# A change to a kernel

A Trainium2 kernel in raw Bass. Each change is traced through the code before it is run; then its result is given, and at the end why.

## The inputs

From the reference program:

~~~python
kernel_name = 'mk_adaln_d1_jaxref_r4_3edea1'
~~~

The reference program's inputs, by name, type and shape:

~~~text
L0_attn_x: float32 [8, 1024, 256]
L0_attn_Wq: float32 [256, 256]
L0_attn_bq: float32 [256]
L0_attn_Wk: float32 [256, 256]
L0_attn_bk: float32 [256]
L0_attn_Wv: float32 [256, 256]
L0_attn_bv: float32 [256]
L0_attn_Wp: float32 [256, 256]
L0_attn_bp: float32 [256]
L0_ffn_wqkv: float32 [2, 256, 1536]
L0_ffn_q_scale: float32 [2, 64]
L0_ffn_k_scale: float32 [2, 64]
L0_ffn_wo: float32 [2, 512, 256]
L0_ffn_ln_g: float32 [2, 256]
L0_ffn_ln_b: float32 [2, 256]
L0_ffn_w1: float32 [2, 256, 1364]
L0_ffn_b1: float32 [2, 1364]
L0_ffn_w2: float32 [2, 682, 256]
L0_ffn_b2: float32 [2, 256]
L0_c: float32 [8, 256]
L0_wmod: float32 [256, 1536]
~~~

## The kernel

This version passes the check below. Parts that the changes do not touch are left out, as marked.

~~~python
from contextlib import ExitStack
import numpy as np
import concourse.bass as bass
from concourse import mybir
F32 = mybir.dt.float32
F32R = mybir.dt.float32r
BF16 = mybir.dt.bfloat16
I32 = mybir.dt.int32
ALU = mybir.AluOpType
ACT = mybir.ActivationFunctionType
AX = mybir.AxisListType
P = 128
B, T, C = 8, 1024, 256
TB = T // P
CK = C // P
# ... lines 16 to 49 left out
    def __init__(self, nc, ctx):
        self.nc, self.ctx, self.all, self.signals = nc, ctx, [], []
# ... lines 52 to 54 left out
def prime(nc, signals):
    with nc.Block() as block:
        @block.sync
        def _(sp):
            for s in signals[0::NENG]:
                sp.sem_inc(s.sem, s.at(0, 0))
        @block.gpsimd
        def _(pool):
            for s in signals[1::NENG]:
                pool.sem_inc(s.sem, s.at(0, 0))
        @block.scalar
        def _(act):
            for s in signals[2::NENG]:
                act.sem_inc(s.sem, s.at(0, 0))
        @block.tensor
        def _(pe):
            for s in signals[3::NENG]:
                pe.sem_inc(s.sem, s.at(0, 0))
        @block.vector
        def _(dve):
            for s in signals[4::NENG]:
                dve.sem_inc(s.sem, s.at(0, 0))
class Signal:
    def __init__(self, sems, nc, name, per, by=1):
        self.sem, self.per, self.by, self.seen = sems.enter_context(nc.semaphore(name)), per, by, 0
        sems.signals.append(self)
    def at(self, i, n):
        return i * (self.per * self.by) + ((self.per + n) * self.by + 1)
    def before(self, i, n):
        return self.at(i, n - self.per)
class Chain(Signal):
    def start(self, eng, i):
        self.eng, self.i, self.seen = eng, i, 0
# ... lines 88 to 99 left out
    chain.step(eng.scalar_tensor_tensor(out=tmp, in0=tmp, scalar=-0.5, in1=v, op0=ALU.mult, op1=ALU.mult))
    return eng.scalar_tensor_tensor(out=y, in0=tmp, scalar=1.5, in1=y, op0=ALU.add, op1=ALU.mult)
# ... lines 102 to 119 left out
        exp_done = sems.enter_context(nc.semaphore("m_exp_done"))
# ... lines 121 to 125 left out
        stored = sems.enter_context(nc.semaphore("m_stored"))
# ... lines 127 to 202 left out
MATRICES = (0, CK, 1, CK + 1)
# ... lines 204 to 223 left out
    closing = [x for g, n in later_groups for x in step_fills(g, n, 0, "closing")]
# ... lines 225 to 227 left out
ORDERS = fill_orders()
SLOT_OF = {what: n % NSLOT for n, (what, _) in enumerate(ORDERS["body"])}
# ... lines 230 to 232 left out
    for what, _ in sorted(ORDERS["body"], key=lambda x: groups_first(x[0]) if x[0][0] in "su" else (0, ())):
# ... lines 234 to 237 left out
COUNT_OF, FILLS_OF = fill_counts()
def fills_before():
    before = {}
    for mode, order in ORDERS.items():
        last = {} if mode == "lead" else {SLOT_OF[what]: (what, at - 1) for what, at in ORDERS["body"]}
        for what, at in order:
# ... lines 244 to 246 left out
FILL_BEFORE = fills_before()
# ... lines 248 to 251 left out
        sig = lambda name, per, by=1: Signal(sems, nc, name, per, by)
        plain = lambda name: sems.enter_context(nc.semaphore(name))
# ... lines 254 to 283 left out
        e_t = sb("a_e_t", [P, 2, 4, 512])
# ... lines 285 to 295 left out
        const_made = plain("a_const_made")
        hi_split = plain("a_w_hi_split")
        lo_split = plain("a_w_lo_split")
# ... lines 299 to 309 left out
        full = {key: sig(f"a_{key[0]}_full{key[1]}", n) for key, n in FILLS_OF.items()}
        read = {key: sig(f"a_{key[0]}_read{key[1]}", n) for key, n in FILLS_OF.items()}
# ... lines 312 to 330 left out
        gated = sig("a_gated", 4)
# ... lines 332 to 340 left out
        f_stored = sig("a_f_stored", 1, 16)
# ... lines 342 to 366 left out
        rows_of = lambda dram, i: dram[i].rearrange("(t p) c -> p t c", p=P)
# ... lines 368 to 646 left out
                def read_of(what, a):
                    _, _, back, k = slot_of(what)
                    pe.wait_ge(back.sem, back.at(a, k + 1))
# ... lines 650 to 740 left out
                def meet_values(g, n, a):
                    half, s = STEPS1[n]
                    lo = max(512 * half, P * s) - 512 * half
                    for pair in range(2):
                        read_of(("s", g, n, pair), a)
                    if g == 0 and s % 2 == 0 and s >= 4 * half:
                        read_of(("v", s // 2), a)
                    if s == 0:
                        pe.wait_ge(out_read.sem, out_read.at(a, 2 * g + half))
                    for h in range(4):
                        mm = pe.matmul(outp[32 * h:32 * h + VW, lo:512], v_t[:, s, 4 * g + h, :],
                                       e_t[:, (g * NSTEP + n) % 2, h, 0:512 - lo],
                                       start=(s == 0), stop=(s == 4 * half + 3))
                    mm.then_inc(values_met.sem, 1)
# ... lines 755 to 1009 left out
NWIN = T // WIN
PAIRS = H2 // 2
NPP = NWIN * PAIRS
INNER = H2 * D2
HID = C * 4 * 2 // 3
HK = -(-HID // P)
# ... lines 1016 to 1019 left out
UNIT = 2
UT = UNIT * WIN
NU = NWIN // UNIT
FIRST = -6
TURN_LAG = 3
MEET_LAG = TURN_LAG + 1
OUT_LAG = MEET_LAG + 1
E_RING = TURN_LAG + 1
# ... lines 1028 to 1031 left out
    return [(0, w), (1, w - 1)] if w % K_RING == 0 else [(0, w - 1), (1, w)]
# ... lines 1033 to 1040 stand in the diff
    freqs = np.arange(T, dtype=f)[:, None] * (f(1.0) / f(10000.0) ** (half / f(D2)))[None, :]
# ... lines 1042 to 1045 left out
    rows = np.stack([cos * scale, sin * scale, cos / scale, sin / scale]).astype(f)
# ... lines 1047 to 1071 stand in the diff
        if pp % PAIRS == PAIRS - 1 and 0 <= (pp + 1) // PAIRS < NWIN:
            slots["t"].append(("kT", (pp + 1) // PAIRS))
# ... lines 1074 to 1078 left out
        for piece, u, m in sorted(MLP_AT.get(pp, ()), key=lambda x: x[0] == "hT"):
# ... lines 1080 to 1084 left out
        if 0 <= pp - MEET_LAG < NPP and (pp - MEET_LAG) % PAIRS == 0:
            slots["ot"].append(("oT", (pp - MEET_LAG) // PAIRS))
        if 0 <= pp - OUT_LAG < NPP and (pp - OUT_LAG) % PAIRS == PAIRS - 1:
# ... lines 1088 to 1093 stand in the diff
                final):
    with ExitStack() as ctx:
        sb = lambda name, shape, dt=F32: ctx.enter_context(nc.sbuf_tensor(f"{pre}_{name}", shape, dt))
        ps = lambda name, shape, dt=F32: ctx.enter_context(nc.psum_tensor(f"{pre}_{name}", shape, dt))
        sig = lambda name, per, by=1: Signal(sems, nc, f"{pre}_{name}", per, by)
        plain = lambda name: sems.enter_context(nc.semaphore(f"{pre}_{name}"))
        part = lambda name, shape: [sb(f"{name}_{x}", shape, F32R) for x in ("hi", "lo")]
        wqkv_p = part("wqkv", [P, CK, 3 * INNER])
        wo_p = part("wo", [P, PAIRS, C])
# ... lines 1103 to 1113 left out
        fl = sb("fl", [P, TB, C])
        fr = sb("fr", [P, TB, C])
        x1_l = sb("x1_l", [P, UNIT, C]) if final else None
        hs = sb("hs", [P, TB, P])
# ... lines 1118 to 1132 left out
        total = sb("total", [P, NPP, 2])
        share = sb("share", [P, NPP, 2])
        e = sb("e", [P, E_RING, 2, 2 * WIN])
        e_t = sb("e_t", [P, 2, 4, WIN])
        o_p = part("o", [P, PAIRS, WIN])
# ... lines 1138 to 1144 left out
        h_t = part("h_t", [P, CK, UT])
# ... lines 1146 to 1150 left out
        full = {n: sig(f"full_{n}", sum(1 for f in fills if f[0] != "oT")) for n, fills in FILLS.items()}
        read = {n: sig(f"read_{n}", len(fills)) for n, fills in FILLS.items()}
        const_made = plain("const_made")
        stage_zero = plain("stage_zero")
        raw_loaded = [plain(f"raw_loaded{n}") for n in range(7)]
        hi_split = plain("hi_split")
        lo_split = plain("lo_split")
        small_loaded = plain("small_loaded")
        tab_loaded = plain("tab_loaded")
        tab_made = plain("tab_made")
        f_loaded = [sig(f"f_loaded{half}", 2, 16) for half in range(2)]
        gate_loaded = sig("gate_loaded", 1, 16)
        x1_loaded = sig("x1_loaded", NU, 16)
        f_hi = sig("f_hi", 4)
# ... lines 1165 to 1172 left out
        rotated = sig("rotated", NWIN)
        exp_done = sig("exp_done", NPP)
        q_hi = sig("q_hi", NWIN)
        k_hi = sig("k_hi", NWIN)
        share_done = sig("share_done", NPP)
        e_done = sig("e_done", NPP)
        pairs_met = sig("pairs_met", NPP)
        o_hi = sig("o_hi", NWIN)
        shifted = sig("shifted", 2 * NWIN - 1, 16)
        normed = sig("normed", NU)
        h_ready = sig("h_ready", 2 * NU)
        h_hi = sig("h_hi", NU)
        h_lo = sig("h_lo", NU)
        gelu_done = sig("gelu_done", HK * NU)
        multiplied = sig("multiplied", 2 * NU)
        hid_hi = sig("hid_hi", 2 * NU)
        hid_lo = sig("hid_lo", 2 * NU)
        b2_added = sig("b2_added", NU)
        gated = sig("gated", NU)
        finished = sig("finished", NU)
        f_stored = [sig(f"f_stored{u}", 1, 16) for u in range(NU)]
# ... lines 1194 to 1197 left out
        def loop(eng, body):
            if turns == 1:
                body(0)
            else:
                with eng.Fori(0, turns) as i:
                    body(i)
# ... lines 1204 to 1209 stand in the diff
        w1_raw = [x[:, 0:2 * HPAD].rearrange("p (a n) -> p a n", a=2) for x in (fr_flat, ag_flat)]
# ... lines 1211 to 1214 left out
        pieces = [(wqkv_raw[n], wqkv_p[0][:, n, :], wqkv_p[1][:, n, :]) for n in range(CK)]
        pieces += [(w1_raw[n], w1_p[0][:, n, :, :], w1_p[1][:, n, :, :]) for n in range(CK)]
        pieces += [(w2_tail, w2_p[0][:, HK - 1, :], w2_p[1][:, HK - 1, :]),
                   (wo_raw, wo_p[0][:, :, :], wo_p[1][:, :, :]),
                   (w2_raw, w2_p[0][:, 0:HK - 1, :], w2_p[1][:, 0:HK - 1, :])]
        W1_PIECE, TAIL_PIECE = CK, 2 * CK
# ... lines 1221 to 1227 stand in the diff
                sp.dma_start(wqkv_raw[n], wqkv[n * P:(n + 1) * P, :]).then_inc(raw_loaded[n], 16)
            for u in range(NU // 2):
                sp.dma_start(fl[:, blocks_of(u), :], rows_of(f_in, 0, u)).then_inc(f_loaded[u // 2].sem, 16)
# ... lines 1231 to 1237 left out
            sp.dma_start(w2_tail[0:HLAST, :], w2[(HK - 1) * P:HID, :]).then_inc(raw_loaded[TAIL_PIECE], 16)
            sp.dma_start(wo_raw, wo.rearrange("(k p) c -> p k c", p=P)).then_inc(raw_loaded[TAIL_PIECE + 1], 16)
            sp.dma_start(w2_raw, w2[0:(HK - 1) * P, :].rearrange("(k p) c -> p k c", p=P))\
              .then_inc(raw_loaded[TAIL_PIECE + 2], 16)
# ... lines 1242 to 1249 stand in the diff
                for a in range(2):
# ... lines 1251 to 1253 left out
                                 .rearrange("(p m) -> p m", m=1)).then_inc(small_loaded, 16)
# ... lines 1255 to 1297 stand in the diff
                pool.memset(raw[:, :, HID:HPAD], 0.0).then_inc(stage_zero, 1)
            pool.memset(fr[:, TB - UNIT:TB, :], 0.0).then_inc(stage_zero, 1)
            pool.memset(hs[:, :, :], 0.0).then_inc(stage_zero, 1)
# ... lines 1301 to 1308 left out
            pool.affine_select(out=ident[:, :], in_=ident[:, :], compare_op=ALU.not_equal, fill=1.0, base=0,
                               pattern=[[-1, P]], channel_multiplier=1).then_inc(const_made, 1)
            m = mask[:, :, :].rearrange("p a (b n) -> p (a b) n", b=2)
            pool.affine_select(out=m[:, 0:4:3, :], in_=m[:, 0:4:3, :], compare_op=ALU.is_ge, fill=MASKED,
                               base=0, pattern=[[0, 2], [1, WIN]], channel_multiplier=-1).then_inc(const_made, 1)
# ... lines 1314 to 1319 stand in the diff
# ... lines 1320 to 1327 left out
            def body(i, closing=False):
# ... lines 1329 to 1333 left out
                def scale_k(w):
                    pool.wait_ge(summed_parts.sem, summed_parts.at(i, 2 * w + 2))
                    pool.wait_ge(inv_done.sem, inv_done.at(i, w + 1))
# ... lines 1337 to 1345 stand in the diff
                def piece_of_mlp(piece, u, m):
# ... lines 1347 to 1354 left out
# ... lines 1355 to 1361 stand in the diff
                        name, n, _ = FILL_AT[(piece, u, m)]
# ... lines 1363 to 1375 stand in the diff
                        if 0 <= pp - 1 < NPP:
# ... lines 1377 to 1383 left out
        def _(act):
# ... lines 1385 to 1387 left out
            act.wait_ge(const_made, n_const - 1)
# ... lines 1389 to 1397 stand in the diff
                    if what == "v":
                        if w >= 3:
                            act.wait_ge(pairs_met.sem, pairs_met.at(i, PAIRS * (w - 1)))
# ... lines 1401 to 1423 left out
                def exponentials(pp):
# ... lines 1425 to 1431 left out
                    ins.then_inc(exp_done.sem, 1)
                def inverse_root(done, k, seeded, out, src, log):
# ... lines 1434 to 1444 stand in the diff
                    if piece == "moments":
                        inverse_root(var_done, u + 2, rstd_seeded, rstd[:, :], var[:, :], var_log[:, :])
                    elif piece == "hT":
                        act.wait_ge(h_ready.sem, h_ready.at(i, 2 * (u + 2)))
                        act.activation(h_t[0][:, :, :], h_scaled[:, :, :], ACT.Copy).then_inc(h_hi.sem, 1)
# ... lines 1450 to 1456 stand in the diff
                        if m == HK - 1:
                            act.preload_act_table_set("natural_log_exp_and_others")
# ... lines 1459 to 1467 stand in the diff
                            for c in range(CK):
                                src, _ = wait_full(("fT", half, c))
                                act.activation(turned[0][:, c, 1 + 512 * half:513 + 512 * half], src[:, :], ACT.Copy)\
                                    .then_inc(f_hi.sem, 1)
# ... lines 1472 to 1477 stand in the diff
# ... lines 1478 to 1499 left out
                    for x in pieces_at(pp, closing):
                        if x[0] != "moments":
# ... lines 1502 to 1512 stand in the diff
                eng.activation(dst, src, ACT.Copy).then_inc(read[name].sem, 1)
            loop(act, body)
        @block.tensor
        def _(pe):
            pe.wait_ge(const_made, n_const - 1)
            def body(i, closing=False):
                def fill(what):
# ... lines 1520 to 1528 stand in the diff
                    return mm
                def turn_f(half):
                    pe.wait_ge(f_loaded[half].sem, f_loaded[half].at(i, 2))
# ... lines 1532 to 1560 left out
                def scores(pp):
# ... lines 1562 to 1566 left out
                    for j, (a, b) in enumerate(((0, 0), (1, 0), (0, 1))):
                        for hh, (slot, done) in enumerate(to):
                            rows = slice(D2 * hh, D2 * (hh + 1))
                            mm = pe.matmul(slot[:, lo:2 * WIN], q_p[a][rows, w % 2, p, :],
                                           k_p[b][rows, p, key_slots(w), :],
# ... lines 1572 to 1579 stand in the diff
                            at = (2 * hh + b) * WIN
# ... lines 1581 to 1592 stand in the diff
                            mm = pe.matmul(bank["ot"][D2 * hh:D2 * (hh + 1), p * WIN:(p + 1) * WIN],
# ... lines 1594 to 1601 stand in the diff
                                   p == 0, p == PAIRS - 1)
                    mm.then_inc(done, 1)
                def piece_of_mlp(piece, u, m):
                    if piece == "hT":
                        pe.wait_ge(normed.sem, normed.at(i, u + 2))
                        slot, done = fill((piece, u, m))
                        for c in range(CK):
                            for t in range(UNIT):
                                at = c * UT + t * P
# ... lines 1611 to 1618 stand in the diff
# ... lines 1619 to 1622 left out
                    elif piece == "w2":
                        slot, done = fill((piece, u, m))
# ... lines 1625 to 1640 stand in the diff
# ... lines 1641 to 1651 left out
                        if pp % PAIRS == 3 and 0 <= (pp + 1) // PAIRS < NWIN:
# ... lines 1653 to 1658 stand in the diff
        @block.vector
        def _(dve):
            for n, (raw, hi, lo) in enumerate(pieces):
                dve.wait_ge(hi_split, n + 1)
                dve.tensor_tensor(lo, raw, hi.bitcast(F32), ALU.subtract).then_inc(lo_split, 1)
            dve.wait_ge(const_made, n_const - 1)
# ... lines 1665 to 1673 stand in the diff
# ... lines 1674 to 1701 left out
                        dve.wait_ge(full["et"].sem, full["et"].at(i, k + 1))
# ... lines 1703 to 1719 left out
                def key_lo(w):
                    src, back = wait_full(("kT", w))
                    dve.wait_ge(k_hi.sem, k_hi.at(i, w + 1))
# ... lines 1723 to 1730 stand in the diff
                    if pp >= 2:
                        dve.wait_ge(pairs_met.sem, pairs_met.at(i, pp - 1))
                    lo = 1 if pp < PAIRS else 0
                    dve.tensor_copy(e_t[:, pp % 2, :, :].rearrange("p (h b) t -> p h b t", h=2)[:, :, lo:, :],
                                    src[:, :].rearrange("p (h b t) -> p h b t", h=2, b=2)[:, :, lo:, :])\
                        .then_inc(back, 1)
                def split_f(half):
                    for c in range(CK):
                        dve.wait_ge(f_hi.sem, f_hi.at(i, CK * half + c + 1))
                        name, _, _ = FILL_AT[("fT", half, c)]
# ... lines 1741 to 1762 stand in the diff
# ... lines 1763 to 1777 left out
                def piece_of_mlp(piece, u, m):
# ... lines 1779 to 1782 left out
                    elif piece == "hT":
                        src, back = wait_full((piece, u, m))
# ... lines 1785 to 1788 left out
# ... lines 1789 to 1797 stand in the diff
                            name, n, _ = FILL_AT[(piece, u, m)]
                            dve.wait_ge(read[name].sem, read[name].at(i, n + 1))
                            dve.sem_inc(multiplied.sem, 1)
                    elif piece == "w2":
                        src, back = wait_full((piece, u, m))
# ... lines 1803 to 1809 left out
                def late_pieces(pp):
# ... lines 1811 to 1817 stand in the diff
                        if pp == FIRST:
# ... lines 1819 to 1824 stand in the diff
                            shares(pp - 1)
                        if pp == 0:
                            dve.memset(var_tmp[:, 0:1], 0.0)
                        if 0 <= pp < NPP:
# ... lines 1829 to 1836 stand in the diff
# ... lines 1837 to 1842 left out
                    if not closing:
# ... lines 1844 to 1849 left out
                        if 0 <= pp - OUT_LAG < NPP and (pp - OUT_LAG) % PAIRS == PAIRS - 1:
# ... lines 1851 to 1858 stand in the diff
_INS = (["L0_attn_x", "L0_c", "L0_wmod"] + ["L0_attn_W" + n for n in "qkvp"] + ["L0_attn_b" + n for n in "qkvp"]
        + ["L0_ffn_" + n for n in ("wqkv", "q_scale", "k_scale", "wo", "ln_g", "ln_b", "w1", "b1", "w2", "b2")])
DEPTH = 2
def stage(nc, program, *args):
    with ExitStack() as ctx:
        sems = Semaphores(nc, ctx)
        program(nc, sems, *args)
        clear(nc, sems.all)
def build(nc, ins, tables, out, turns=B):
# ... lines 1868 to 1879 left out
        final = layer == DEPTH - 1
# ... lines 1881 to 1897 left out
~~~

## The check

Each version is built for the chip and then run in the instruction-level simulator with its race detector on. The run must end, and the outputs must be finite and agree with the reference within bounds. A version can fail by a data race, a semaphore race, a deadlock, NaN or inf, wrong values, a read of memory that it has not written, or a refusal by the build. The simulator fills memory that was never written with NaN and refuses most reads of bytes that still belong to an earlier tile.

## Change 1, to the kernel above

~~~diff
--- before.py
+++ after.py
@@ -1033,8 +1033,10 @@
 def key_slots(w):
     slots = [u % K_RING for _, u in key_blocks(w)]
     return slice(slots[0], slots[-1] + 1, max(slots[-1] - slots[0], 1))
-STEPS = NPP + OUT_LAG
-F_LATER = FIRST + 3
+SPAN = NPP - FIRST
+F_LATER = 2
+def carried(pp):
+    return pp + SPAN if pp + SPAN < NPP + OUT_LAG else None
 def rotary_tables():
     f = np.float32
     half = np.arange(0, D2, 2, dtype=f)
@@ -1047,25 +1049,34 @@
     return np.ascontiguousarray(rows.reshape(4, NWIN, P, D2).transpose(0, 2, 1, 3)).reshape(4, T, D2)
 def plan_mlp():
     plan = {}
-    put = lambda step, *piece: plan.setdefault(step, []).append(piece)
-    for u, s in ((-1, FIRST), (0, 13), (1, 21), (2, 29)):
+    put = lambda step, piece, u, m: plan.setdefault(step if step < NPP else step - SPAN, [])\
+        .append((piece, u if step < NPP else u - NU, m))
+    for u, s in ((-1, 1), (0, 13), (1, 21), (2, 29)):
         put(s, "moments", u, None)
         put(s + 1, "norm", u, None)
         put(s + 2, "hT", u, None)
         for m in range(HK):
             put(s + 3, "ag", u, m)
         put(s + 4, "product", u, None)
-        put(s + 5 + int(u < 0), "w2", u, None)
-    assert max(plan) < STEPS and sum(len(x) for x in plan.values()) == NU * (5 + HK)
+        put(s + 5, "w2", u, None)
+    assert max(plan) < NPP and sum(len(x) for x in plan.values()) == NU * (5 + HK)
     return plan
 MLP_AT = plan_mlp()
 def plan_fills():
     slots = {name: [] for name in ("p", "t", "s0", "s1", "et", "ot", "m0", "m1")}
     n_m = 0
-    for pp in range(FIRST, STEPS):
+    for pp in range(FIRST, NPP):
         if pp in (FIRST, F_LATER):
-            slots["et"].append(("fT", int(pp == F_LATER), 0))
-            slots["ot"].append(("fT", int(pp == F_LATER), 1))
+            for c, name in enumerate(("et", "ot") if pp == F_LATER else ("s0", "s1")):
+                slots[name].append(("fT", int(pp == F_LATER), c))
+        late = carried(pp)
+        if late is not None:
+            if late - TURN_LAG < NPP:
+                slots["et"].append(("et", late - TURN_LAG))
+            if late - MEET_LAG < NPP and (late - MEET_LAG) % PAIRS == 0:
+                slots["ot"].append(("oT", (late - MEET_LAG) // PAIRS))
+            if (late - OUT_LAG) % PAIRS == PAIRS - 1:
+                slots["t"].append(("wo", (late - OUT_LAG) // PAIRS))
         for what, step in (("q", -6), ("k", -5), ("v", 0)):
             if (pp - step) % PAIRS == 0 and 0 <= (pp - step) // PAIRS < NWIN:
                 slots["p"].append((what, (pp - step) // PAIRS))
@@ -1088,6 +1099,7 @@
             slots["t"].append(("wo", (pp - OUT_LAG) // PAIRS))
     return slots
 FILLS = plan_fills()
+LATE_FILLS = {("et", pp) for pp in range(NPP - TURN_LAG, NPP)} | {("oT", NWIN - 1), ("wo", NWIN - 2), ("wo", NWIN - 1)}
 FILL_AT = {f: (name, n, sum(1 for x in fills[:n] if x[0] != "oT"))
            for name, fills in FILLS.items() for n, f in enumerate(fills)}
 def layer_stage(nc, sems, pre, f_in, f_out, tables, wqkv, qs, ks, wo, lg, lb, w1, b1, w2, b2, mod_dram, x1_dram, turns,
@@ -1204,6 +1216,10 @@
             body(turns, closing=True)
         def pieces_at(pp, closing):
             return [x for x in MLP_AT.get(pp, ()) if x[1] < 0 or not closing]
+        def item_at(signal, i, n, ago):
+            return signal.at(i, n - ago * signal.per)
+        def fill_at(signal, i, n, what, ago):
+            return item_at(signal, i, n + 1, ago - int(what in LATE_FILLS))
         sample_before = lambda i, closing: turns - 1 if closing or turns == 1 else (i + (turns - 1)) % turns
         blocks_of = lambda u: slice(UNIT * (u % NU), UNIT * (u % NU) + UNIT)
         rows_of = lambda dram, i, u: dram[i, UT * (u % NU):UT * (u % NU + 1), :].rearrange("(t p) c -> p t c", p=P)
@@ -1221,7 +1237,7 @@
         n_loads = [2 if W1_PIECE <= n < TAIL_PIECE else 1 for n in range(len(pieces))]
         NSMALL = 2 + 4 + 1
         NTAB = 4 + 2
-        n_const = 8 + int(final)
+        n_const = 14 + int(final)
         @block.sync
         def _(sp):
             for n in range(CK):
@@ -1242,8 +1258,10 @@
             for n in range(4):
                 sp.dma_start(tab[:, n // 2, n % 2, :, :], tables[n].rearrange("(p w) d -> p w d", p=P))\
                   .then_inc(tab_loaded, 16)
-            for u in range(NU // 2, NU):
+            for u in range(NU // 2, NU - 1):
                 sp.dma_start(fl[:, blocks_of(u), :], rows_of(f_in, 0, u)).then_inc(f_loaded[u // 2].sem, 16)
+            if final:
+                sp.dma_start(x1_l[:, :, :], rows_of(x1_dram, turns - 1, -2)).then_inc(x1_loaded.sem, 16)
             with nc.allow_non_contiguous_dma(reason="vectors that go one value to a partition"):
                 sp.dma_start(ln_g[:, :], lg.rearrange("(k p) -> p k", p=P)).then_inc(small_loaded, 16)
                 sp.dma_start(ln_b[:, :], lb.rearrange("(k p) -> p k", p=P)).then_inc(small_loaded, 16)
@@ -1255,43 +1273,47 @@
             sp.dma_start(b2_r[:, 0, :], b2.partition_broadcast(P)).then_inc(small_loaded, 16)
             def body(i, closing=False):
                 before = sample_before(i, closing)
-                if final:
-                    sp.wait_ge(finished.sem, finished.before(i, NU))
-                    sp.dma_start(x1_l[:, :, :], rows_of(x1_dram, before, -1)).then_inc(x1_loaded.sem, 16)
-                for pp in range(FIRST, STEPS):
-                    if not closing and 0 <= pp - OUT_LAG < NPP and (pp - OUT_LAG) % PAIRS == PAIRS - 1:
+                def shift(w, ago):
+                    _, n, _ = FILL_AT[("wo", w)]
+                    sp.wait_ge(read["t"].sem, fill_at(read["t"], i, n, ("wo", w), ago))
+                    sp.dma_start(hs[1:P, w, :], fr[0:P - 1, w, P:C]).then_inc(shifted.sem, 16)
+                    if w + 1 < NWIN:
+                        sp.dma_start(hs[0:1, w + 1, :], fr[P - 1:P, w, P:C]).then_inc(shifted.sem, 16)
+                def load_unit(u, sample):
+                    sp.dma_start(fl[:, blocks_of(u), :], rows_of(f_in, sample, u)).then_inc(f_loaded[u // 2].sem, 16)
+                for pp in range(FIRST, NPP):
+                    late = carried(pp)
+                    if late is not None and (late - OUT_LAG) % PAIRS == PAIRS - 1:
+                        shift((late - OUT_LAG) // PAIRS, 1)
+                        if late == NPP + OUT_LAG - 1 and not closing:
+                            load_unit(NU - 1, i)
+                    if not closing and 0 <= pp - OUT_LAG and (pp - OUT_LAG) % PAIRS == PAIRS - 1:
                         w = (pp - OUT_LAG) // PAIRS
-                        _, n, _ = FILL_AT[("wo", w)]
-                        sp.wait_ge(read["t"].sem, read["t"].at(i, n + 1))
-                        sp.dma_start(hs[1:P, w, :], fr[0:P - 1, w, P:C]).then_inc(shifted.sem, 16)
-                        if w + 1 < NWIN:
-                            sp.dma_start(hs[0:1, w + 1, :], fr[P - 1:P, w, P:C]).then_inc(shifted.sem, 16)
+                        shift(w, 0)
                         if w % UNIT == UNIT - 1:
-                            u = w // UNIT
-                            nxt = 0 if turns == 1 else (i + 1) % turns
-                            sp.dma_start(fl[:, blocks_of(u), :], rows_of(f_in, nxt, u))\
-                              .then_inc(f_loaded[u // 2].sem, 16)
+                            load_unit(w // UNIT, 0 if turns == 1 else (i + 1) % turns)
                     for piece, u, m in pieces_at(pp, closing):
                         if piece != "w2":
                             continue
                         name, n, _ = FILL_AT[(piece, u, m)]
                         if final:
-                            sp.wait_ge(finished.sem, finished.at(i, u + 2))
+                            sp.wait_ge(finished.sem, finished.at(i, u + 3))
                         else:
                             sp.wait_ge(read[name].sem, read[name].at(i, n + 1))
                         sp.dma_start(rows_of(f_out, before if u < 0 else i, u), fr[:, blocks_of(u), :])\
                           .then_inc(f_stored[u % NU].sem, 16)
-                        if final and not closing:
+                        if final and u == -2:
+                            sp.dma_start(x1_l[:, :, :], rows_of(x1_dram, before, -1)).then_inc(x1_loaded.sem, 16)
+                        elif final and not closing:
                             if u == -1:
                                 sp.dma_start(gate_r[:, 0, :], mod_dram[i, NMOD - 1, :].partition_broadcast(P))\
                                   .then_inc(gate_loaded.sem, 16)
-                            if u + 1 < NU - 1:
-                                sp.dma_start(x1_l[:, :, :], rows_of(x1_dram, i, u + 1)).then_inc(x1_loaded.sem, 16)
+                            sp.dma_start(x1_l[:, :, :], rows_of(x1_dram, i, u + 1)).then_inc(x1_loaded.sem, 16)
             loop(sp, body)
             for u in range(NU):
-                sp.wait_ge(f_stored[u].sem, f_stored[u].at(turns, int(u == NU - 1)))
+                sp.wait_ge(f_stored[u].sem, f_stored[u].at(turns, int(u >= NU - 2)))
             for half in range(2):
-                sp.wait_ge(f_loaded[half].sem, f_loaded[half].at(turns, 2))
+                sp.wait_ge(f_loaded[half].sem, f_loaded[half].at(turns, 2 - half))
         @block.gpsimd
         def _(pool):
             for raw in w1_raw:
@@ -1314,6 +1336,12 @@
             pool.affine_select(out=m[:, 1:3, :], in_=m[:, 1:3, :], compare_op=ALU.is_ge,
                                fill=MASKED, base=0, pattern=[[0, 2], [-1, WIN]], channel_multiplier=1)\
                 .then_inc(const_made, 1)
+            pool.memset(e[:, E_RING - 1, :, :], 0.0).then_inc(const_made, 1)
+            pool.memset(total[:, :, :], 1.0).then_inc(const_made, 1)
+            pool.memset(e_t[:, :, :, :], 0.0).then_inc(const_made, 1)
+            pool.memset(fl[:, TB - UNIT:TB, :], 0.0).then_inc(const_made, 1)
+            for x in h_t:
+                pool.memset(x[:, :, :].bitcast(F32), 0.0).then_inc(const_made, 1)
             pool.wait_ge(tab_loaded, 16 * NTAB)
             for a in range(2):
                 scales = qk_scale[:, a, :].rearrange("p (r d) -> p r d", r=2)
@@ -1337,9 +1365,9 @@
                     pool.tensor_tensor(qk_rot[:, 1, :, :], qk_rot[:, 1, :, :],
                                        inv[:, w, H2:2 * H2].unsqueeze(2).broadcast_to([P, H2, D2]), ALU.mult)\
                         .then_inc(rotated.sem, 1)
-                def share_out(pp):
+                def share_out(pp, ago=0):
                     lo = WIN if pp < PAIRS else 0
-                    pool.wait_ge(share_done.sem, share_done.at(i, pp + 1))
+                    pool.wait_ge(share_done.sem, item_at(share_done, i, pp + 1, ago))
                     weights = e[:, pp % E_RING, :, lo:]
                     pool.tensor_tensor(weights, weights, share[:, pp, :].unsqueeze(2)
                                        .broadcast_to([P, 2, 2 * WIN - lo]), ALU.mult).then_inc(e_done.sem, 1)
@@ -1355,7 +1383,7 @@
                     elif piece == "product":
                         for half in range(2):
                             ms = slice(HK // 2 * half, HK // 2 * (half + 1))
-                            pool.wait_ge(hid_hi.sem, hid_hi.at(i, 2 * (u + 1) + half + 1))
+                            pool.wait_ge(hid_hi.sem, hid_hi.at(i, 2 * (u + 2) + half + 1))
                             pool.tensor_tensor(hid_p[1][:, ms, :], ag[:, ms, 0, :], hid_p[0][:, ms, :].bitcast(F32),
                                                ALU.subtract).then_inc(hid_lo.sem, 1)
                     elif piece == "w2" and final:
@@ -1363,13 +1391,15 @@
                         pool.wait_ge(read[name].sem, read[name].at(i, n + 1))
                         if u >= 0:
                             pool.wait_ge(gate_loaded.sem, gate_loaded.at(i, 1))
-                        pool.wait_ge(x1_loaded.sem, x1_loaded.at(i, u + 2))
+                        pool.wait_ge(x1_loaded.sem, x1_loaded.at(i, u + 3))
                         rows = fr[:, blocks_of(u), :]
                         pool.tensor_tensor(rows, rows, gate_r[:, :, :].broadcast_to([P, UNIT, C]), ALU.mult)\
                             .then_inc(gated.sem, 1)
-                        pool.wait_ge(gated.sem, gated.at(i, u + 2))
+                        pool.wait_ge(gated.sem, gated.at(i, u + 3))
                         pool.tensor_tensor(rows, rows, x1_l[:, :, :], ALU.add).then_inc(finished.sem, 1)
-                for pp in range(FIRST, STEPS):
+                for pp in range(FIRST, NPP):
+                    if carried(pp) == NPP:
+                        share_out(NPP - 1, ago=1)
                     if not closing:
                         if pp % PAIRS == 1 and (pp + 3) // PAIRS < NWIN:
                             rotate((pp + 3) // PAIRS)
@@ -1389,9 +1419,9 @@
             act.preload_act_table_set("natural_log_exp_and_others")
             def body(i, closing=False):
                 act_steps.start(act, i)
-                def wait_full(what):
+                def wait_full(what, ago=0):
                     name, n, k = FILL_AT[what]
-                    act.wait_ge(full[name].sem, full[name].at(i, k + 1))
+                    act.wait_ge(full[name].sem, fill_at(full[name], i, k, what, ago))
                     return bank[name], read[name].sem
                 def take_projected(what, w):
                     src, back = wait_full((what, w))
@@ -1434,11 +1464,10 @@
                     act.wait_ge(done.sem, done.at(i, k))
                     act_steps.step(act.activation(log, src, ACT.Ln))
                     act.activation(out, log, ACT.Exp, scale=-0.5).then_inc(seeded.sem, 1)
-                def values_hi(w):
-                    act.wait_ge(pairs_met.sem, pairs_met.at(i, PAIRS * (w + 1)))
+                def values_hi(w, ago=0):
+                    act.wait_ge(pairs_met.sem, item_at(pairs_met, i, PAIRS * (w + 1), ago))
                     if w:
-                        _, _, k = FILL_AT[("wo", w - 1)]
-                        act.wait_ge(full["t"].sem, full["t"].at(i, k + 1))
+                        wait_full(("wo", w - 1), ago)
                     act.activation(o_p[0][:, :, :].rearrange("p a t -> p (a t)"), bank["ot"][:, :], ACT.Copy)\
                         .then_inc(o_hi.sem, 1)
                 def piece_of_mlp(piece, u, m):
@@ -1450,7 +1479,7 @@
                     elif piece == "ag":
                         if m == 0:
                             act.preload_act_table(ACT.Gelu)
-                            act.wait_ge(multiplied.sem, multiplied.at(i, 2 * (u + 1)))
+                            act.wait_ge(multiplied.sem, multiplied.at(i, 2 * (u + 2)))
                         src, _ = wait_full((piece, u, m))
                         act.activation(ag[:, m, 1, :], src[:, UT:2 * UT], ACT.Gelu, bias=b1_c[:, 1, m:m + 1])\
                             .then_inc(gelu_done.sem, 1)
@@ -1459,9 +1488,10 @@
                     elif piece == "product":
                         for half in range(2):
                             ms = slice(HK // 2 * half, HK // 2 * (half + 1))
-                            act.wait_ge(multiplied.sem, multiplied.at(i, 2 * (u + 1) + half + 1))
+                            act.wait_ge(multiplied.sem, multiplied.at(i, 2 * (u + 2) + half + 1))
                             act.activation(hid_p[0][:, ms, :], ag[:, ms, 0, :], ACT.Copy).then_inc(hid_hi.sem, 1)
-                for pp in range(FIRST, STEPS):
+                for pp in range(FIRST, NPP):
+                    late = carried(pp)
                     if not closing:
                         if pp in (FIRST, F_LATER):
                             half = int(pp == F_LATER)
@@ -1472,6 +1502,12 @@
                         if pp == FIRST:
                             act.wait_ge(lo_split, len(pieces))
                             act.wait_ge(small_loaded, 16 * NSMALL)
+                    if late is not None:
+                        if late - TURN_LAG < NPP:
+                            take_turned(act, i, late - TURN_LAG, ago=1)
+                        if (late - MEET_LAG) % PAIRS == PAIRS - 1:
+                            values_hi((late - MEET_LAG) // PAIRS, ago=1)
+                    if not closing:
                         if pp % PAIRS == 2 and (pp + 6) // PAIRS < NWIN:
                             take_projected("q", (pp + 6) // PAIRS)
                         if pp % PAIRS == 3 and (pp + 5) // PAIRS < NWIN:
@@ -1502,11 +1538,11 @@
                             piece_of_mlp(*x)
                 if not closing:
                     act_steps.end()
-            def take_turned(eng, i, pp):
+            def take_turned(eng, i, pp, ago=0):
                 name, n, k = FILL_AT[("et", pp)]
-                eng.wait_ge(full[name].sem, full[name].at(i, k + 1))
+                eng.wait_ge(full[name].sem, fill_at(full[name], i, k, ("et", pp), ago))
                 if pp >= 2:
-                    eng.wait_ge(pairs_met.sem, pairs_met.at(i, pp - 1))
+                    eng.wait_ge(pairs_met.sem, item_at(pairs_met, i, pp - 1, ago))
                 lo = 1 if pp < PAIRS else 0
                 dst = e_t[:, pp % 2, :, :].rearrange("p (h b) t -> p h b t", h=2)[:, :, lo:, :]
                 src = bank[name][:, :].rearrange("p (h b t) -> p h b t", h=2, b=2)[:, :, lo:, :]
@@ -1520,9 +1556,9 @@
                     name, n, _ = FILL_AT[what]
                     pe.wait_ge(read[name].sem, read[name].at(i, n))
                     return bank[name], full[name].sem
-                def read_of(what):
+                def read_of(what, ago=0):
                     name, n, _ = FILL_AT[what]
-                    pe.wait_ge(read[name].sem, read[name].at(i, n + 1))
+                    pe.wait_ge(read[name].sem, fill_at(read[name], i, n, what, ago))
                 def three(out, lhs, rhs, first, last):
                     for j, (a, b) in enumerate(((0, 0), (0, 1), (1, 0))):
                         mm = pe.matmul(out, lhs(a), rhs(b), start=(first and j == 0), stop=(last and j == 2))
@@ -1572,8 +1608,8 @@
                                            start=(j == 0), stop=(j == 2))
                             if j == 2:
                                 mm.then_inc(done, 1)
-                def turn_weights(pp):
-                    pe.wait_ge(e_done.sem, e_done.at(i, pp + 1))
+                def turn_weights(pp, ago=0):
+                    pe.wait_ge(e_done.sem, item_at(e_done, i, pp + 1, ago))
                     slot, done = fill(("et", pp))
                     for hh in range(2):
                         for b in range(1 if pp < PAIRS else 0, 2):
@@ -1581,12 +1617,12 @@
                             mm = pe.transpose(slot[:, at:at + WIN], e[:, pp % E_RING, hh, b * WIN:(b + 1) * WIN],
                                               ident[:, :])
                     mm.then_inc(done, 1)
-                def meet_values(pp):
+                def meet_values(pp, ago=0):
                     w, p = pp // PAIRS, pp % PAIRS
-                    read_of(("et", pp))
+                    read_of(("et", pp), ago)
                     if p == 0:
                         slot, _ = fill(("oT", w))
-                        read_of(("v", w))
+                        read_of(("v", w), ago)
                     first = 1 if w == 0 else 0
                     for hh in range(2):
                         for b, u in key_blocks(w):
@@ -1594,8 +1630,8 @@
                                            v[:, u % 3, 2 * p + hh, :], e_t[:, pp % 2, 2 * hh + b, :],
                                            start=(b == first), stop=(b == 1))
                     mm.then_inc(pairs_met.sem, 1)
-                def project_out(w):
-                    read_of(("oT", w))
+                def project_out(w, ago=0):
+                    read_of(("oT", w), ago)
                     slot, done = fill(("wo", w))
                     for p in range(PAIRS):
                         mm = three(slot[:, 0:C], lambda a: o_p[a][:, p, :], lambda b: wo_p[b][:, p, :],
@@ -1611,8 +1647,6 @@
                                 mm = pe.transpose(slot[:, at:at + P], hn[:, t, c * P:(c + 1) * P], ident[:, :])
                         mm.then_inc(done, 1)
                     elif piece == "ag":
-                        if u < 0 and m == 0:
-                            pe.wait_ge(lo_split, len(pieces))
                         pe.wait_ge(h_lo.sem, h_lo.at(i, u + 2))
                         slot, done = fill((piece, u, m))
                         for a in range(2):
@@ -1625,16 +1659,25 @@
                         for t in range(UNIT):
                             for m in range(HK):
                                 if t == 0 and m % (HK // 2) == 0:
-                                    pe.wait_ge(hid_lo.sem, hid_lo.at(i, 2 * (u + 1) + m // (HK // 2) + 1))
+                                    pe.wait_ge(hid_lo.sem, hid_lo.at(i, 2 * (u + 2) + m // (HK // 2) + 1))
                                 mm = three(slot[:, t * C:(t + 1) * C], lambda a: hid_p[a][:, m, t * P:(t + 1) * P],
                                            lambda b: w2_p[b][:, m, :], m == 0, m == HK - 1)
                         mm.then_inc(done, 1)
-                for pp in range(FIRST, STEPS):
+                for pp in range(FIRST, NPP):
+                    late = carried(pp)
                     if not closing:
                         if pp in (FIRST, F_LATER):
                             turn_f(int(pp == F_LATER))
                         if pp == FIRST:
                             pe.wait_ge(lo_split, CK)
+                    if late is not None:
+                        if late - TURN_LAG < NPP:
+                            turn_weights(late - TURN_LAG, ago=1)
+                        if late - MEET_LAG < NPP:
+                            meet_values(late - MEET_LAG, ago=1)
+                        if late == NPP + OUT_LAG - 1:
+                            project_out(NWIN - 1, ago=1)
+                    if not closing:
                         if pp % PAIRS == 2 and (pp + 6) // PAIRS < NWIN:
                             project("q", (pp + 6) // PAIRS)
                         if pp % PAIRS == 3 and (pp + 5) // PAIRS < NWIN:
@@ -1653,6 +1696,9 @@
                             turn_qk("kT", (pp + 1) // PAIRS)
                         if 0 <= pp - OUT_LAG < NPP and (pp - OUT_LAG) % PAIRS == PAIRS - 1:
                             project_out((pp - OUT_LAG) // PAIRS)
+                    if late == NPP:
+                        pe.wait_ge(lo_split, len(pieces))
+                        project_out(NWIN - 2, ago=1)
                     for x in sorted(pieces_at(pp, closing), key=lambda x: x[0] == "hT"):
                         piece_of_mlp(*x)
             loop(pe, body)
@@ -1665,9 +1711,9 @@
             def body(i, closing=False):
                 dve_steps.start(dve, i)
                 step = dve_steps.step
-                def wait_full(what):
+                def wait_full(what, ago=0):
                     name, n, k = FILL_AT[what]
-                    dve.wait_ge(full[name].sem, full[name].at(i, k + 1))
+                    dve.wait_ge(full[name].sem, fill_at(full[name], i, k, what, ago))
                     return bank[name], read[name].sem
                 def sum_squares(w):
                     dve.wait_ge(squared.sem, squared.at(i, w + 1))
@@ -1723,8 +1769,8 @@
                     hi, lo = (x[:, :, w % K_RING, :] for x in k_p)
                     dve.tensor_tensor(lo, src[:, :].rearrange("p (a t) -> p a t", a=PAIRS), hi.bitcast(F32),
                                       ALU.subtract).then_inc(back, 1)
-                def shares(pp):
-                    dve.wait_ge(exp_done.sem, exp_done.at(i, pp + 1))
+                def shares(pp, ago=0):
+                    dve.wait_ge(exp_done.sem, item_at(exp_done, i, pp + 1, ago))
                     dve.reciprocal(share[:, pp, :], total[:, pp, :]).then_inc(share_done.sem, 1)
                 def take_turned(pp):
                     src, back = wait_full(("et", pp))
@@ -1741,22 +1787,22 @@
                         cols = slice(1 + 512 * half, 513 + 512 * half)
                         dve.tensor_tensor(turned[1][:, c, cols], bank[name][:, :], turned[0][:, c, cols].bitcast(F32),
                                           ALU.subtract).then_inc(read[name].sem, 1)
-                def values_lo(w):
-                    dve.wait_ge(o_hi.sem, o_hi.at(i, w + 1))
+                def values_lo(w, ago=0):
+                    dve.wait_ge(o_hi.sem, item_at(o_hi, i, w + 1, ago))
                     dve.tensor_tensor(o_p[1][:, :, :].rearrange("p a t -> p (a t)"), bank["ot"][:, :],
                                       o_p[0][:, :, :].rearrange("p a t -> p (a t)").bitcast(F32), ALU.subtract)\
                         .then_inc(read["ot"].sem, 1)
-                def add_attention(w):
-                    src, back = wait_full(("wo", w))
+                def add_attention(w, ago=0):
+                    src, back = wait_full(("wo", w), ago)
                     stored = f_stored[w // UNIT]
-                    dve.wait_ge(stored.sem, stored.at(i, 1) if w // UNIT == NU - 1 else stored.at(i, 0))
+                    dve.wait_ge(stored.sem, stored.at(i, int(w // UNIT == NU - 2)))
                     dve.tensor_tensor(fr[:, w, :], src[:, 0:C], fl[:, w, :], ALU.add).then_inc(back, 1)
                 def moments(u):
                     w = UNIT * (u % NU)
-                    _, n, _ = FILL_AT[("wo", w + UNIT - 1)]
-                    count = lambda signal, n: signal.before(i, n) if u < 0 else signal.at(i, n)
-                    dve.wait_ge(read["t"].sem, count(read["t"], n + 1))
-                    dve.wait_ge(shifted.sem, count(shifted, min(2 * (w + UNIT), 2 * NWIN - 1)))
+                    last = ("wo", w + UNIT - 1)
+                    _, n, _ = FILL_AT[last]
+                    dve.wait_ge(read["t"].sem, fill_at(read["t"], i, n, last, int(u < 0)))
+                    dve.wait_ge(shifted.sem, item_at(shifted, i, min(2 * (w + UNIT), 2 * NWIN - 1), int(u < 0)))
                     for t in range(UNIT):
                         dve.bn_stats(stats[:, t, 0, :], fr[:, w + t, 0:P])
                         ins = dve.bn_stats(stats[:, t, 1, :], hs[:, w + t, :])
@@ -1789,9 +1835,9 @@
                         dve.sem_inc(back, 1)
                     elif piece == "ag":
                         if m == 0:
-                            dve.wait_ge(hid_lo.sem, hid_lo.at(i, 2 * (u + 1)))
+                            dve.wait_ge(hid_lo.sem, hid_lo.at(i, 2 * (u + 2)))
                         src, back = wait_full((piece, u, m))
-                        dve.wait_ge(gelu_done.sem, gelu_done.at(i, HK * (u + 1) + m + 1))
+                        dve.wait_ge(gelu_done.sem, gelu_done.at(i, HK * (u + 2) + m + 1))
                         dve.scalar_tensor_tensor(out=ag[:, m, 0, :], in0=src[:, 0:UT], scalar=b1_c[:, 0, m:m + 1],
                                                  in1=ag[:, m, 1, :], op0=ALU.add, op1=ALU.mult).then_inc(back, 1)
                         if m % (HK // 2) == HK // 2 - 1:
@@ -1811,7 +1857,10 @@
                     for x in pieces_at(pp, closing):
                         if x[0] in ("w2", "moments", "norm", "hT"):
                             piece_of_mlp(*x)
-                for pp in range(FIRST, STEPS):
+                for pp in range(FIRST, NPP):
+                    late = carried(pp)
+                    if late == NPP:
+                        shares(NPP - 1, ago=1)
                     if not closing:
                         if pp in (FIRST, F_LATER):
                             split_f(int(pp == F_LATER))
@@ -1819,6 +1868,12 @@
                             dve.wait_ge(const_made, n_const)
                             dve.wait_ge(tab_made, 4)
                             dve.wait_ge(small_loaded, 16 * NSMALL)
+                    if late is not None:
+                        if (late - MEET_LAG) % PAIRS == PAIRS - 1:
+                            values_lo((late - MEET_LAG) // PAIRS, ago=1)
+                        if (late - OUT_LAG) % PAIRS == PAIRS - 1:
+                            add_attention((late - OUT_LAG) // PAIRS, ago=1)
+                    if not closing:
                         if 0 <= pp < NPP:
                             scores_met(pp)
                         if 0 <= pp - 1 < NPP:
@@ -1829,8 +1884,6 @@
                             row_tops(pp)
                         if pp % PAIRS == 2 and 0 <= (pp + 2) // PAIRS < NWIN:
                             query_lo((pp + 2) // PAIRS)
-                    if pp < 0:
-                        late_pieces(pp)
                     if closing:
                         activated(pp, 0, 3)
                     else:
@@ -1851,8 +1904,7 @@
                             add_attention((pp - OUT_LAG) // PAIRS)
                         if pp % PAIRS == 1 and (pp + 3) // PAIRS < NWIN:
                             inverse_norms((pp + 3) // PAIRS)
-                    if pp >= 0:
-                        late_pieces(pp)
+                    late_pieces(pp)
                 if not closing:
                     dve_steps.end()
             loop(dve, body)
~~~

### Trace

1. The hunks in order.
- Constants: `STEPS` goes; `SPAN`, `carried` and `F_LATER = 2` come.
- `plan_mlp`: steps at or above NPP move to `step - SPAN` with `u - NU`.
- `plan_fills`: fT half 0 moves to banks s0/s1; carried et, oT and wo fills are added.
- `LATE_FILLS`, `item_at` and `fill_at` are new wait arithmetic.
- `n_const` goes from 8 to 14.
- SP: one f load moves into the body, x1_l is preloaded, `shift` and `load_unit` appear, and the end waits change.
- Pool: six memsets (e slot 3, total, e_t, fl tail, two h_t), `share_out(..., ago)`, and indices u+2/u+3.
- ACT: `wait_full`, `values_hi`, `take_turned` gain `ago`; a late block is added; the multiplied indices change.
- PE: `ago` on turn, meet and project; a late block; the lo_split wait moves.
- DVE: `ago` on shares, values_lo, add_attention; moments waits; a late block; `late_pieces` now comes last.

2. Sizes. The bank use `p * WIN` and `PAIRS`-spaced steps fit WIN=128, NWIN=8, PAIRS=4, NPP=32, NU=4, HK=6. Then SPAN=38. `carried`: -6→32, -5→33, -4→34, -3→35, -2→36, -1→None. The late block does et 29, 30, 31 at pp -6, -5, -4; meets 28..31 at -6..-3; projects window 6 at -6 and window 7 at -2; and shares(31) and share_out(31) at -6.

3. MLP plan. u=2 starts at 29: moments 29, norm 30, hT 31, then ag at -6, product at -5 and w2 at -4, all as u=-2. ag and product therefore run over u=-2..1, so `2 * (u + 2)` and `HK * (u + 2)` count from zero. moments, norm and hT run over -1..2 and keep u+2. PE's `h_lo.at(i, u + 2)` for u=-2 is at(i,0), the previous iteration's last hT. These counts agree with issue order.

4. Loads and stores. f_loaded[1] starts with one load (u=2), and unit 3 arrives at pp=-2 after `shift(7, 1)`, so `turn_f(1)` at pp=2 finds at(i,2). The end wait `2 - half` matches 2+2·turns loads on f_loaded[0] and 1+2·turns on f_loaded[1]. No mismatch here.

5. Bank fills. oT 7 is first on ot, so `fill` waits read at(i,0). `read_of(("oT", 6), 1)` is not in LATE_FILLS: at(i, 9-9)=at(i,0), the previous iteration's last read. et 29 is late, so `ago - 1` = 0 and the wait is at(i,k+1). `fill_at` knows that late fills are counted in the current iteration. The fill counters hold.

6. Do the item counters know the same? `item_at` returns `signal.at(i, n - ago * signal.per)`, with no correction for late items. Take share_done, per 32. Priming adds at(0,0) = 33, that is, a whole sample -1 is already counted. The loop body of i=0 then runs `shares(NPP - 1, ago=1)` for real at pp=-6, because `if late == NPP:` stands outside any test on i. That raises share_done to 34.

7. Pool's wait in the same step is `pool.wait_ge(share_done.sem, item_at(share_done, i, pp + 1, ago))` with pp=31, ago=1, i=0: at(0, 32-32) = 33. The primed value already meets it. Pool may read `share[:, 31, :]` before `dve.reciprocal(share[:, pp, :], ...)` writes it.

8. Could another wait order those two? In Pool's loop `share_out(NPP - 1, ago=1)` is the first statement. The printed prelude before it waits for `tab_loaded`; that comes from SP's DMAs. DVE reaches the reciprocal after all its lo splits and const_made. The const_made edge runs from Pool to DVE, which is the wrong direction. No printed wait makes Pool follow DVE's reciprocal. The Trainium skill's architecture page says engines run in parallel and synchronise only through semaphores.

9. Does it heal later? Iteration 0 adds 32 increments (31, then 0..30), so it ends at 65 = at(1,0). At i=1 the wait for item 31 is at(1,0)=65, again met by shares(30), while shares(31) makes 66. In the middle of i=0, `share_out(5)` waits at(0,6)=39; the counter reads 39 after shares(31) and 0..4, so item 5 may still be missing. Every share wait is one item short.

10. Other item signals with late items. pairs_met gets four late meets: `take_turned(29, ago=1)` waits at(i,28-32)=at(i,-4), while pair 27 completes at at(i,0). `values_hi(7, 1)` waits at(i,0), met before pairs 28..31, though its fill wait on wo 6 orders only what PE issued before that projection. e_done has one late share_out, so `turn_weights(31)` waits at(i,0), before share_out(31) of this iteration. shifted: moments u=-1 waits at(i,15-15)=at(i,0), before the carried shift DMAs into hs. o_hi is likewise one short: `values_lo(7, 1)` waits at(i,0).

11. exp_done has no late item, so `shares(31, ago=1)` at at(i,0) is correct. The defect is confined to signals whose increments moved into the late block.

12. First-touch memory. Iteration 0's `project_out(6)` reads o_p, and no printed line writes o_p before it; hidden staging or memsets might, so this stays open. share[31] is a similar case: if Pool arrives first, it reads unwritten bytes. Both might show as NaN, depending on timing or on unseen lines.

13. const_made: six new memsets follow the masks, and PE waits only `n_const - 1`, but in this kernel that covers h_t[1]'s memset before ag u=-2 reads it.

14. Weighing: the share_done wait is satisfied by priming alone, and the pair of accesses to share[:, 31, :] by Pool and DVE is unordered on every schedule, in the first loop step; pairs_met, e_done and shifted repeat the fault. NaN from an early read is possible but schedule-dependent. The forecast is a data race, seen first between DVE's reciprocal and Pool's multiply on share.

Verdict before the run: it fails with a data race (chance of passing: 5 in 100).

### Result

The version read memory that it had not written, or went out of bounds.

~~~text
RuntimeError: Attempt to read data for sbuf tensor b0_o_hi (id: 95) accessed memory that's potentially conflicting with
  - a_v_t (line 250, 
~~~

## Trying a fix

Step 12 names this fault: b0_o_hi, id 95, is `o_p[0]`; a_v_t belongs to the earlier stage, and the message is cut there. Repair needs both `o_p` halves written first. Steps 6 to 10 need priming without late items, covering direct waits too; PE's full wait is a precaution.

~~~diff
--- before.py
+++ after.py
@@ -58,24 +58,25 @@
         def _(sp):
             for s in signals[0::NENG]:
-                sp.sem_inc(s.sem, s.at(0, 0))
+                sp.sem_inc(s.sem, s.at(0, -s.late))
         @block.gpsimd
         def _(pool):
             for s in signals[1::NENG]:
-                pool.sem_inc(s.sem, s.at(0, 0))
+                pool.sem_inc(s.sem, s.at(0, -s.late))
         @block.scalar
         def _(act):
             for s in signals[2::NENG]:
-                act.sem_inc(s.sem, s.at(0, 0))
+                act.sem_inc(s.sem, s.at(0, -s.late))
         @block.tensor
         def _(pe):
             for s in signals[3::NENG]:
-                pe.sem_inc(s.sem, s.at(0, 0))
+                pe.sem_inc(s.sem, s.at(0, -s.late))
         @block.vector
         def _(dve):
             for s in signals[4::NENG]:
-                dve.sem_inc(s.sem, s.at(0, 0))
+                dve.sem_inc(s.sem, s.at(0, -s.late))
 class Signal:
     def __init__(self, sems, nc, name, per, by=1):
         self.sem, self.per, self.by, self.seen = sems.enter_context(nc.semaphore(name)), per, by, 0
+        self.late = 0
         sems.signals.append(self)
     def at(self, i, n):
@@ -1192,4 +1193,6 @@
         o_hi = sig("o_hi", NWIN)
         shifted = sig("shifted", 2 * NWIN - 1, 16)
+        for s, n in ((share_done, 1), (e_done, 1), (pairs_met, MEET_LAG), (o_hi, 1), (shifted, 3)):
+            s.late = n
         normed = sig("normed", NU)
         h_ready = sig("h_ready", 2 * NU)
@@ -1238,5 +1241,5 @@
         NSMALL = 2 + 4 + 1
         NTAB = 4 + 2
-        n_const = 14 + int(final)
+        n_const = 16 + int(final)
         @block.sync
         def _(sp):
@@ -1341,5 +1344,5 @@
             pool.memset(e_t[:, :, :, :], 0.0).then_inc(const_made, 1)
             pool.memset(fl[:, TB - UNIT:TB, :], 0.0).then_inc(const_made, 1)
-            for x in h_t:
+            for x in h_t + o_p:
                 pool.memset(x[:, :, :].bitcast(F32), 0.0).then_inc(const_made, 1)
             pool.wait_ge(tab_loaded, 16 * NTAB)
@@ -1551,5 +1554,5 @@
         @block.tensor
         def _(pe):
-            pe.wait_ge(const_made, n_const - 1)
+            pe.wait_ge(const_made, n_const)
             def body(i, closing=False):
                 def fill(what):
~~~

Both `o_p` halves are zeroed before PE passes `const_made`, and two more increments match `n_const = 16`. Priming lower by 1, 1, 4, 1 and 3 items makes every `item_at` and direct wait name the intended item. The risk is a left-out line: likely waits on `b2_added` may still count the old unit order, another carried buffer may be unwritten, or a lower primed count may starve an unseen wait. Printed counts close without a cycle. Chance of passing: 64 in 100.

The patched version passed the check.

The run confirms that the patched version passes the check (it was not run on a chip). Zeroing `o_p` cures the early read, and the lower priming restores the missing item waits. It gives up no part of the change; PE's start now also waits for the last memset. The priming hunks and PE's `n_const` wait were not run alone. The forecast's worry over `b2_added` guessed at left-out lines.

## Why change 1 failed

The deciding rule comes from the check's statement: most reads of bytes that still belong to an earlier tile are refused, so a buffer must be written before it is read, even for a sample that does not exist. In iteration 0 only priming stands behind the wait on `("oT", 6)`, and `values_hi(7, ago=1)`, the first write of `o_p[0]`, waits for window 6's projection, so it cannot come first. Before the change, each window's projection followed its own `values_hi` in the same iteration.

The second fault has its rule in the code: a carried item runs for real in iteration 0, so where the waits count it as an item of the previous iteration, priming must not count it too. Before the change only work of the MLP's unit -1 was carried. It was counted as the current iteration's first item, as in `normed.at(i, u + 2)`, and none of the five item signals had a carried increment, so `at(0, 0)` was the right start.

By the code, a chip (not run) would get a meaningless result from the `o_p` read for a sample that does not exist, whose rows the closing pass stores again; this read alone troubles only the checker. The short item waits concern real samples too.

The trace in hindsight. Step 12 reached the place and left it open as dependent on timing or unseen lines. The timing part was checkable: `values_hi` waits for `("wo", w - 1)`, so ACT's write cannot come first. Step 5 computed the wait `at(i, 0)` and called it "the previous iteration's last read" without asking what that means at i = 0. The printed list of new memsets, which omits `o_p`, was the other sign.

Step 14 therefore ranked a race above a read that is early on every schedule.

The counts of steps 6, 7, 9 and 10 hold on recount: 33, 34, 39 and 65 are right. The second fault they name is real by the code, though no run showed it alone; the patched version removes it through `s.late`. For step 13, PE in the patched version waits for the full `n_const`, which covers the last memset.

To carry over. When the tail of one loop iteration is carried into the start of the next, run the first iteration with only primed semaphores. List every buffer the carried instructions read, and find for each an initial write ordered before that read. Then check each carried item's count: either its waits count it in the current iteration, as `fill_at` does for `LATE_FILLS`, or priming must leave it out, as `s.late` does.
